# A change to a kernel

A Trainium2 kernel in raw Bass. Each change is traced through the code before it is run; then its result is given, and at the end why.

## The inputs

The reference program's inputs, by name, type and shape:

~~~text
x: float32 [32, 128, 128]
ctx_1024: float32 [32, 128, 128]
mask_BxS2_if1: int32 [32, 128]
mask_BxS2_ik1: int32 [32, 128]
L0_xattn_W0: float32 [128, 128]
L0_xattn_W1: float32 [128, 128]
L0_ffn_router_w: float32 [8, 128]
L0_ffn_w1: float32 [8, 512, 128]
L0_ffn_b1: float32 [8, 512]
L0_ffn_w2: float32 [8, 128, 512]
L0_ffn_b2: float32 [8, 128]
L1_xattn_Wq: float32 [128, 128]
L1_xattn_bq: float32 [128]
L1_xattn_Wk: float32 [128, 128]
L1_xattn_bk: float32 [128]
L1_xattn_Wv: float32 [128, 128]
L1_xattn_bv: float32 [128]
L1_xattn_Wp: float32 [128, 128]
L1_xattn_bp: float32 [128]
L1_ffn_router_w: float32 [8, 128]
L1_ffn_router_b: float32 [8]
L1_ffn_W: float32 [8, 128, 256]
L1_ffn_V: float32 [8, 128, 256]
L1_ffn_W_out: float32 [8, 256, 128]
L2_xattn_ln1_w: float32 [128]
L2_xattn_ln1_b: float32 [128]
L2_xattn_ln2_w: float32 [128]
L2_xattn_ln2_b: float32 [128]
L2_xattn_Wq: float32 [128, 1024]
L2_xattn_Wkv: float32 [128, 2048]
L2_xattn_Wo: float32 [1024, 128]
L2_ffn_gate_w: float32 [128, 8]
L2_ffn_gate_up_w: float32 [8, 128, 512]
L2_ffn_down_w: float32 [8, 256, 128]
L3_xattn_Wq_w: float32 [128, 128]
L3_xattn_Wq_b: float32 [128]
L3_xattn_Wk_w: float32 [128, 128]
L3_xattn_Wk_b: float32 [128]
L3_ffn_gate_w: float32 [128, 8]
L3_ffn_w1: float32 [8, 128, 512]
L3_ffn_b1: float32 [8, 512]
L3_ffn_w2: float32 [8, 512, 128]
L3_ffn_b2: float32 [8, 128]
~~~

## The kernel

This version passes the check below. Parts that the changes do not touch are left out, as marked.

~~~python
from contextlib import ExitStack
import itertools
import concourse.bass as bass
from concourse import mybir
import numpy as np
ALU = mybir.AluOpType
ACT = mybir.ActivationFunctionType
AX = mybir.AxisListType
F32 = mybir.dt.float32
BF16 = mybir.dt.bfloat16
I32 = mybir.dt.int32
U32 = mybir.dt.uint32
F32R = mybir.dt.float32r
F16 = mybir.dt.float16
P = 128
B = 32
G = 4
# ... lines 18 to 26 left out
SCATTERED = (0, 1, 2, 3)
KEPT = (0, 2, 3)
REGION = B * P + P
SLOTS = 8
# ... lines 31 to 57 left out
        self.counter.value = self.base + turns * len(self.names)
# ... lines 59 to 65 left out
        self.sem, self.value = sem, 0
# ... lines 67 to 77 left out
def build(nc, A, out):
    with ExitStack() as top:
# ... lines 80 to 94 left out
        XN = PAIRED[:, 0:B * P].rearrange("p (t d) -> p t d", d=P)
# ... lines 96 to 121 left out
        DEST = sb("pair_rows", [P, TILES_TOP2], U32)
# ... lines 123 to 126 left out
        tile_rows = sb("tile_rows", [P, SLOTS, P + 1])
# ... lines 128 to 139 left out
        ys = nc.dram_tensor("expert_rows", [2 * B * P + TILES_TOP2 * P, P], F32).ap()
# ... lines 141 to 146 left out
        W = 4
# ... lines 148 to 173 left out
        pairs_here = [counter(f"pairs_here{w}") for w in range(W)]
        sorted_in = [counter(f"sorted_in{i}") for i in range(SLOTS)]
        tile_loaded = [counter(f"tile_loaded{i}") for i in range(SLOTS)]
        tile_stored = [counter(f"tile_stored{i}") for i in range(SLOTS)]
        tile_scattered = [counter(f"tile_scattered{i}") for i in range(SLOTS)]
# ... lines 179 to 193 left out
        pairs_staged = counter("pairs_staged")
        pairs_combined = counter("pairs_combined")
# ... lines 196 to 244 left out
        def flat(ap):
            return ap.rearrange("p a d -> p (a d)")
# ... lines 247 to 310 left out
        dve_done.value, pool_done.value = 1, 4
# ... lines 312 to 314 left out
        def load_the_rest(sp, bsp, mbf, mraw):
            def load(dst, src, by_element=False, c=loaded):
                sp.dma_start(dst, src, allow_slow_non_contiguous=by_element).then_inc(c.sem, 16)
# ... lines 318 to 323 left out
            for name, width in BIAS_PARTS:
                at = BIAS_AT[name][0] // P
                src = A[name] if len(A[name].shape) == 1 else A[name].rearrange("e f -> (e f)")
                load(braw[:, at:at + width // P], src.rearrange("(p c) -> p c", p=P), c=split_raw)
# ... lines 328 to 362 left out
        rows_loaded.value, weights_b.value = 16, 32
# ... lines 364 to 394 left out
        def stats_of(dve, st, w, src):
            for j in range(G):
                dve.bn_stats(st["stats"][:, w * G + j, :], src(j))
        def known(dve, ch, st, w, src):
            stats_of(dve, st, w, src)
            ch.link()
            aggregate_stream(dve, st, w)
        def norm_rows(dve, ch, i, tail, st, src, dst, signal, free=None, begun=False):
# ... lines 403 to 405 left out
            for w in range(W):
                if free:
                    free(w)
                for j in range(G):
                    n = w * G + j
                    ins = dve.tensor_scalar(dst(w)(j), src(w)(j), st["mv"][:, n, 0:1], st["rstd"][:, n:n + 1],
# ... lines 412 to 424 left out
        def choose_turn(dve, ch, i, ix, hot=None, both=None):
            own = slice(i * N, (i + 1) * N)
# ... lines 427 to 453 left out
        def combine_stream(dve, ch, i, w, layer):
            if layer in SCATTERED:
                dve.wait_ge(pairs_here[w].sem, i * 16 + (pairs_here[w].value + 16))
# ... lines 457 to 495 left out
        def tail_dve(dve, ch, g, i, S, tl, logits_bank, hot=None):
# ... lines 497 to 516 left out
        def tail_pe(pe, i, S, tl, layer, turn_bank, logits_bank, behind=None):
# ... lines 518 to 534 left out
        def tail_act(act, g, i, S, tl, turn_bank, st, kept=None):
# ... lines 536 to 549 left out
        def carve(big, at, shape):
            n = int(np.prod(shape[1:]))
            v = big[:, at:at + n]
            return v.rearrange("p (a b) -> p a b", b=shape[2]) if len(shape) == 3 else v
        def turn_group(pe, bank_, src):
            for j in range(G):
                ins = pe.transpose(bank_[:, j * P:(j + 1) * P], src(j), ident[:, :])
# ... lines 557 to 562 left out
        mixes = [carve(SETB, g * G * KX, [P, G, KX]) for g in range(NG)]
        vx = [carve(SETB, (NG * KX + w * VX) * G, [P, G, VX]) for w in range(W)]
# ... lines 565 to 576 left out
        def load_rows(sp, layer, j, s, free):
            rows = xfirst if layer == 0 else xb
            at = sp.value_load(tile_base[0:1, bass.ds(j, 1)], min_val=0, max_val=E * REGION // P + SPARE_TILES - 1)
            if not isinstance(j, int) or j >= SLOTS:
                free()
            src = rows.rearrange("(t p) d -> t p d", p=P)[bass.ds(at, 1), :, :].rearrange("a p d -> (a p) d")
            sp.dma_start(tile_rows[:, s, :], src).then_inc(tile_loaded[s].sem, 16)
# ... lines 584 to 623 left out
        def spread_second(pool, i, w):
            pool.wait_ge(first_rows_spread[w].sem, (2 * i + 1) * 16 * G)
            at = slice(i * N + w * G, i * N + (w + 1) * G)
# ... lines 627 to 629 left out
        def attention_0():
            with ExitStack() as ph:
# ... lines 632 to 635 left out
                for w in range(W):
                    t = {"keys": carve(SETA1, w * 2 * G * P, [P, 2, G * P]), "cg": carve(SETA2, w * 2 * G * P, [P, G, P]),
                         "probsT": carve(SETA2, (2 * w + 1) * G * P, [P, G, P]), "u": sb_in(ph, "u_rows", [P, G, P]),
# ... lines 639 to 645 left out
                CX = [{"k": flat(t["probs"]), "u": t["u"], "red": carve(flat(t["xu"]), 0, [P, 2, G * 16]), "A": t["A"], "B": t["B"]} for t in T]
# ... lines 647 to 656 left out
                place = carve(flat(Y1[:, :, :]), 2704, [P, N, E])
                picked = carve(flat(Y1[:, :, :]), 3344, [P, 2 * N, E]).rearrange("p (k t) e -> p k t e", k=2)
# ... lines 659 to 662 left out
                scratch = carve(flat(Y1[:, :, :]), 1024, [P, 8, TILES_TOP2])
                marks = carve(flat(Y1[:, :, :]), 1024 + 8 * TILES_TOP2, [P, TILES_TOP2, E])
# ... lines 665 to 777 left out
                        count_group(pe, T[w]["B"], [hot[:, k, w * G:(w + 1) * G, :] for k in range(2)]).then_inc(first_places.sem, 1)
# ... lines 779 to 843 left out
                def _(act):
# ... lines 845 to 877 left out
                    for k, i in enumerate(WEIGHT_ORDER):
# ... lines 879 to 884 left out
                        else:
                            n, step = 256 if i == 17 else 512, HB if i < 8 else 512
                            dst = (SETA1, SETA2, flat(wsmall[:, 2:8, :]))[i // 8]
                            act.copy(dst[:, (i % 8) * step:(i % 8) * step + n], from_[:, 0:n]).then_inc(banks_kept.sem, 1)
# ... lines 889 to 891 left out
                    act.copy(carve(SETB, 0, [P, NG * G, KX])[:, :, VX:KX], ones_by_head.to_broadcast([P, NG * G, 16])).then_inc(ones_placed.sem, 1)
# ... lines 893 to 900 left out
                def _(dve):
                    ch = Chain(dve)
                    def body(w, i, S, t):
                        g, A_ = i * W + w, t["A"]
                        for h in range(2):
# ... lines 906 to 914 left out
                            for j in range(G):
                                dst, add = (t["u"][:, j, :], t["u"][:, j, :]) if h == 0 else (x_tile(g)(j), t["xu"][:, j, :])
                                ins = dve.scalar_tensor_tensor(dst, A_[:, j * P:(j + 1) * P], t["rinv"][:, h, j:j + 1], add, ALU.mult, ALU.add)
# ... lines 918 to 946 left out
                        dve.tensor_tensor(mixes[g][:, 3, 0:VX], t["B"][:, 0:VX], blocks[:, :], ALU.mult).then_inc(S.dve.sem, S.DVE.tick("kv_masked"))
                    def here(i, w):
                        dve.wait_ge(x_loaded[w].sem, i * 16 + 16)
                    def placed(i, w):
                        own, B_ = slice(w * G, (w + 1) * G), T[w]["B"]
# ... lines 952 to 1016 left out
        wqk = carve(SETA2, 2048, [P, HEADS, P])
        wvo = carve(SETA2, 0, [P, HEADS, P])
# ... lines 1019 to 1027 left out
        def route(layer, top, capacity):
            n_tiles = {0: TILES_TOP2, 1: TILES_CAP, 2: TILES_TOP2, 3: TILES_TOP1}[layer]
            with ExitStack() as ph:
# ... lines 1031 to 1173 left out
                def _(act):
# ... lines 1175 to 1179 left out
                    if layer == 1:
                        for i in range(MADE):
                            act.wait_ge(pe_done.sem, pv + 2 + i)
                            src = bank[2 + i % 5]
                            if i < 6:
                                act.copy(head_turned[:, i * 512:(i + 1) * 512], src[:, :]).then_inc(act_done.sem, 1)
                            else:
                                k = i - 6
                                dst = (wqk if k < 4 else wvo)[:, :, :].rearrange("p (q i r) d -> p q i r d", q=2, r=2)[:, k % 4 // 2, :, k % 2, :]
                                src = src[:, :].rearrange("p (i d) -> p i d", d=P)
                                ins = act.mul(dst, src, float(HD) ** -0.5) if k < 4 else act.copy(dst, src)
                                ins.then_inc(act_done.sem, 1)
                @block.tensor
                def _(pe):
# ... lines 1194 to 1196 left out
                    if layer == 1:
                        pe.wait_ge(weights_x.sem, 48)
                        for i in range(MADE):
# ... lines 1200 to 1202 left out
                            for j in range(4):
# ... lines 1204 to 1206 left out
                                else:
                                    k = i - 6
                                    h = 8 * (k % 4 // 2) + 2 * j + k % 2
                                    e = slice((h % 2) * HD, (h % 2 + 1) * HD)
# ... lines 1211 to 1233 left out
        def experts(layer):
# ... lines 1235 to 1241 left out
            UNROLL = SLOTS
            LAG = 6
            scatters = layer in SCATTERED
            kept = layer in KEPT
            arrived = tile_loaded if layer in KEPT else sorted_in
            expert_out = tile_scattered if scatters else tile_stored
            with ExitStack() as ph:
                xr = tile_rows
# ... lines 1250 to 1253 left out
                yo = sb_in(ph, "expert_rows_sb", [P, SLOTS, P])
# ... lines 1255 to 1265 left out
                            step(k, k % UNROLL)
                        return
                    for k in range(-2, 2):
                        step(k, k % UNROLL)
                    with eng.Fori(0, (n_tiles - 4) // UNROLL) as q:
                        for u in range(UNROLL):
                            step(q * UNROLL + (2 + u), (2 + u) % UNROLL)
                    for k in range(2 + (n_tiles - 4) // UNROLL * UNROLL, n_tiles + 1):
                        step(k, k % UNROLL)
                def in_slot(s):
                    return len(range(s, n_tiles, SLOTS))
                def exists(j):
                    return not isinstance(j, int) or 0 <= j < n_tiles
                def beyond(j, n):
                    return not isinstance(j, int) or j >= n
                def slot_is_free(eng, j, s):
                    if isinstance(j, int):
                        if j >= SLOTS:
                            eng.wait_ge(expert_out[s].sem, expert_out[s].value + 16 * (j // SLOTS))
                    else:
                        eng.wait_ge(expert_out[s].sem, (j - s) * (16 // SLOTS) + expert_out[s].value)
                def hidden_bank(s, half):
                    return bank[2 + 2 * (s % 2) + half]
                def expert_of(eng, j):
                    if fixed:
                        return j // 2
                    return eng.value_load(tile_expert[0:1, bass.ds(j, 1)], min_val=0, max_val=E - 1)
                def load_b2(eng):
                    eng.dma_start(b2[:, :], A[f"L{layer}_ffn_b2"].rearrange("(o e) f -> o (e f)", o=1).to_broadcast([P, E * P])).then_inc(b2_loaded.sem, 16)
                @block.sync
                def _(sp):
                    if not gated and not kept:
                        load_b2(sp)
                    def load_tile(j, s):
                        load_rows(sp, layer, j, s, lambda: slot_is_free(sp, j, s))
                    if kept:
                        for j in range(AHEAD, SLOTS):
# ... lines 1303 to 1308 stand in the diff
                                load_tile(q * SLOTS + u, u)
                        for j in range(n_tiles // SLOTS * SLOTS, n_tiles):
# ... lines 1311 to 1316 stand in the diff
                    if not scatters:
                        with sp.Fori(0, n_tiles // UNROLL) as q:
                            for u in range(UNROLL):
                                store(q * UNROLL + u, u)
                        for j in range(n_tiles // UNROLL * UNROLL, n_tiles):
                            store(j, j % SLOTS)
                        for s in range(SLOTS):
                            sp.wait_ge(expert_out[s].sem, expert_out[s].value + 16 * in_slot(s))
                @block.gpsimd
                def _(pool):
                    for j in range(n_tiles + LAG):
                        if j < n_tiles and not kept:
                            if j >= SLOTS:
                                pool.wait_ge(rows_turned.sem, j + (rows_turned.value - SLOTS + 1))
                            pool.indirect_dma_start(xr[:, j % SLOTS, 0:P], None, xn, bass.IndirectOffsetOnAxis(ap=SOURCE[:, j:j + 1], axis=0)).then_inc(sorted_in[j % SLOTS].sem, 16)
                        i = j - LAG
                        if scatters and i >= 0:
# ... lines 1334 to 1340 stand in the diff
                def _(pe):
                    if weights_here:
                        pe.wait_ge(weights_here.sem, weights_here.value)
                    def turn_rows(j, u):
                        if exists(j):
                            if isinstance(j, int):
                                pe.wait_ge(arrived[u].sem, arrived[u].value + 16 * (j // SLOTS + 1))
                            else:
                                pe.wait_ge(arrived[u].sem, (j - u) * (16 // SLOTS) + (arrived[u].value + 16))
                            pe.transpose(bank[u % 2][:, 0:P], xr[:, u, 0:P], ident[:, :]).then_inc(rows_turned.sem, 1)
                    def hidden(j, u):
                        if exists(j):
                            pe.wait_ge(rows_turned_kept.sem, j + (rows_turned_kept.value + 1))
                            if not fixed:
                                pe.wait_ge(weights_placed.sem, j + (weights_placed.value + 1))
                            for n in range(4):
                                c = (n + 2) % 4 if fixed else n
                                w = W1[:, (j // 2) * H1 + c * P:(j // 2) * H1 + (c + 1) * P] if fixed else w1[:, u % 4, c * P:(c + 1) * P]
                                ins = pe.matmul(hidden_bank(u, n // 2)[:, n % 2 * P:(n % 2 + 1) * P], w, xt[:, u % 2, :], start=True, stop=True)
                                if n % 2:
                                    ins.then_inc(hidden_made.sem, 1)
                    def rows_out(j, u):
                        if exists(j):
                            off = expert_of(pe, j) * (NC * P)
                            pe.wait_ge(hidden_kept.sem, j + (hidden_kept.value + 1))
                            if beyond(j, 2):
                                pe.wait_ge(expert_kept.sem, j + (expert_kept.value - 1))
                            out_ = bank[6 + u % 2]
                            for c in range(NC):
                                ins = pe.matmul(out_[:, 0:P], hidT[:, u % 2, c * P:(c + 1) * P], W2[:, bass.ds(off + c * P, P)],
                                                start=(c == 0), stop=(c == NC - 1))
                            ins.then_inc(expert_made.sem, 1)
                    def step(k, u):
                        turn_rows(k + 2, (u + 2) % SLOTS)
                        hidden(k + 1, (u + 1) % SLOTS)
                        rows_out(k, u)
                    run(pe, step)
                @block.scalar
                def _(act):
                    def step(k, u):
                        j, s = k + 1, (u + 1) % SLOTS
# ... lines 1382 to 1391 left out
                        j, s = k - 1, (u - 1) % SLOTS
# ... lines 1393 to 1398 left out
                    if fixed:
                        for whole, parts in HEAD_PARTS:
                            for n in range(QUARTERS):
                                own = slice(n * HEADS // QUARTERS, (n + 1) * HEADS // QUARTERS)
# ... lines 1403 to 1405 left out
                def _(dve):
# ... lines 1407 to 1413 left out
                    def step(k, u):
                        j, s = k - 1, (u - 1) % SLOTS
# ... lines 1416 to 1420 left out
                        j, s = k + 2, (u + 2) % SLOTS
# ... lines 1422 to 1433 left out
                        if fixed and exists(k):
                            if k < QUARTERS * len(HEAD_PARTS):
                                whole, parts = HEAD_PARTS[k // QUARTERS]
                                n = k % QUARTERS
                                own = slice(n * HEADS // QUARTERS, (n + 1) * HEADS // QUARTERS)
# ... lines 1439 to 1443 left out
                        half, last = n_tiles // 2, n_tiles - 4
                        if k < half:
                            for t in range(k * B // half, (k + 1) * B // half):
                                dve.bn_stats(ctx_stats[:, t, :], CT[:, t, :])
                        elif k < last:
                            if k == half:
                                ch.link()
                            for t in range((k - half) * B // (last - half), (k - half + 1) * B // (last - half)):
                                dve.bn_aggr(ctx_mv[:, t, :], ctx_stats[:, t, :])
                        elif k == last:
                            ch.link()
                            ch.link(dve.tensor_scalar(ctx_work[:, 1, :], ctx_mv[:, :, 1], EPS, None, ALU.add))
                            seed_scales(ch, dve, ctx_rstd[:, :], ctx_work)
                        else:
                            refine_scales(ch, dve, ctx_rstd[:, :], ctx_work)
                    run(dve, step)
            for c in (rows_turned, expert_made, rows_turned_kept, hidden_kept, expert_kept):
                c.value += n_tiles
            hidden_made.value += PARTS * n_tiles
            if gated:
                gates_kept.value += n_tiles
            else:
                b2_loaded.value += 16
            if not fixed:
                weights_placed.value += n_tiles
            for s in range(SLOTS):
                arrived[s].value += 16 * in_slot(s)
                expert_out[s].value += 16 * in_slot(s)
        def gather_group(pool, g, top):
            for t in range(g * G, (g + 1) * G):
                for k in range(top):
                    dst = (XN, Y1)[k]
                    pool.indirect_dma_start(dst[:, t, :], None, ys[0:TILES_TOP2 * P, :], bass.IndirectOffsetOnAxis(ap=POS[:, k, t:t + 1], axis=0)).then_inc(gathered[g % 2].sem, 16)
        def group_is_here(pool, g, top):
            pool.wait_ge(gathered[g % 2].sem, gathered[g % 2].value + 16 * G * top * (g // 2 + 1))
            pool.sem_inc(rows_here.sem, 1)
        def close_gathers(top):
# ... lines 1481 to 1496 stand in the diff
                    c.value += 16 * TURNS
            else:
                close_gathers(CHOICES[layer])
        def load_expert_weights(sp, layer):
            W1, W2 = (SETA1, SETA2) if layer in (0, 2) else (SETB1, SETB2)
            done = weights_a if layer in (0, 2) else weights_b
            w1v = W1[:, 0:E * H1].rearrange("p (e f) -> p e f", e=E)
            if layer == 1:
                srcs = [(w1v[:, :, 0:256], A["L1_ffn_W"].rearrange("e d f -> d e f")),
                        (w1v[:, :, 256:512], A["L1_ffn_V"].rearrange("e d f -> d e f")),
                        (W2[:, 0:E * 256].rearrange("p (c d) -> p c d", d=P), A["L1_ffn_W_out"].rearrange("e (c p) d -> p (e c) d", p=P))]
            elif layer == 2:
                srcs = [(w1v, A["L2_ffn_gate_up_w"].rearrange("e d f -> d e f"))]
            else:
                srcs = [(W1[:, :].rearrange("p (e f) -> p e f", f=HB)[:, :, 0:H1], A["L3_ffn_w1"].rearrange("e d f -> d e f")),
                        (W2[:, :].rearrange("p (c d) -> p c d", d=P), A["L3_ffn_w2"].rearrange("e (c p) d -> p (e c) d", p=P))]
            for dst, src in srcs:
                sp.dma_start(dst, src).then_inc(done.sem, 16)
            done.value += 16 * len(srcs)
        def combine_and_store(layer):
            with nc.Block() as block:
                if layer in SCATTERED:
                    @block.scalar
                    def _(act):
                        load_pairs(act, layer)
                else:
                    @block.gpsimd
                    def _(pool):
                        gather_turns(pool, layer)
                @block.vector
                def _(dve):
                    ch = Chain(dve)
                    with dve.Fori(0, TURNS) as i:
                        for w in range(W):
                            if layer in SCATTERED:
                                dve.wait_ge(pairs_here[w].sem, i * 16 + (pairs_here[w].value + 16))
                            else:
                                dve.wait_ge(rows_here.sem, i * W + (w + rows_here.value + 1))
                            combine(dve, ch, i * W + w, layer)
                            dve.sem_inc(combined.sem, 1)
                @block.sync
                def _(sp):
                    with sp.Fori(0, NG) as g:
                        sp.wait_ge(combined.sem, g + 1)
                        sp.dma_start(out[bass.ds(g * G, G), :, :].rearrange("t p d -> p t d"), group(X, g)).then_inc(stored.sem, 16)
                    sp.wait_ge(stored.sem, 16 * NG)
            close_rows(layer)
        def gather_turns(pool, layer):
            top = CHOICES[layer]
            for g in range(NG + 1):
                if g < NG:
                    gather_group(pool, g, top)
                if g >= 1:
                    group_is_here(pool, g - 1, top)
        def attention_1(layer_before):
            assert layer_before in SCATTERED
            with ExitStack() as ph:
                SS = streams(pe=["turn_u", "q", "turn_q", "out", "turn_o", "proj"],
                             act=["u_turned", "q_exp", "q_turned", "o_turned"],
                             dve=["u_normed", "q_less", "o"])
                T = []
                for w in range(W):
                    t = {"q": carve(SETA2, 2048 + w * G * P, [P, G * P]),
                         "u": sb_in(ph, "u_rows1", [P, G, P]), "uT": sb_in(ph, "u_turned1", [P, G, P]),
                         "qT": sb_in(ph, "q_turned", [P, G, P]),
                         "red": sb_in(ph, "head_sums", [P, 2, G * 16]), "dinv": sb_in(ph, "d_inv", [P, G, 32]),
                         "A": bank[2 * w], "B": bank[2 * w + 1]}
                    t["tl"] = tail_tiles(ph, t["u"], t["uT"], w)
                    T.append(t)
                st, st_tail = norm_tiles(ph), norm_tiles(ph)
                turn_ix = sb_in(ph, "turn_index1", [P, N, E], U32)
# ... lines 1568 to 1574 stand in the diff
                    sp.dma_start(head_raw[:, INNER:3 * INNER], A["L2_xattn_Wkv"]).then_inc(weights_x.sem, 16)
                    sp.dma_start(head_o.rearrange("p (c d) -> p c d", d=P), A["L2_xattn_Wo"].rearrange("(c p) d -> p c d", p=P)).then_inc(weights_x.sem, 16)
                    for S in SS:
                        sp.wait_ge(S.pe.sem, S.PE.at(TURNS - 1, "out"))
                    load_expert_weights(sp, 1)
                    sp.wait_ge(ctx_put_away.sem, 16)
                @block.vector
                def _(dve):
                    ch = Chain(dve)
                    def heads(ap):
                        return ap.rearrange("p (h c) -> p h c", c=8)
                    def wide(ap):
                        return ap.unsqueeze(2).to_broadcast([P, G * 16, 8])
                    def less_max(t, name, rows):
                        red = t["red"][:, 0, :].rearrange("p (j h) -> p j h", h=16)
                        ch.link(dve.tensor_reduce(red, rows, AX.X, ALU.max))
                        return dve.tensor_tensor(t[name].rearrange("p (j h c) -> p j h c", h=16, c=8), rows, red.unsqueeze(3).to_broadcast([P, G, 16, 8]), ALU.subtract)
                    def here(i, w):
                        combine_stream(dve, ch, i, w, layer_before)
                    def body(w, i, S, t):
                        g, A_, B_ = i * W + w, t["A"], t["B"]
                        dve.wait_ge(S.pe.sem, S.PE.at(i, "q"))
                        less_max(t, "q", A_.rearrange("p (j h c) -> p j h c", h=16, c=8)).then_inc(S.dve.sem, S.DVE.tick("q_less"))
                        yield
                        dve.wait_ge(S.pe.sem, S.PE.at(i, "out"))
                        three = A_[:, 0:3 * KX].rearrange("p (j c) -> p j c", c=KX)
                        dve.reciprocal(t["dinv"][:, 0:3, :], three[:, :, P:KX])
                        ch.link(dve.reciprocal(t["dinv"][:, 3, :], B_[:, P:KX]))
                        o, q = flat(t["u"][:, :, :]), t["q"].rearrange("p (j h c) -> p j h c", h=16, c=8)
                        dve.tensor_tensor(t["u"][:, 0:3, :].rearrange("p j (h c) -> p j h c", c=8), three[:, :, 0:P].rearrange("p j (h c) -> p j h c", c=8),
                                          t["dinv"][:, 0:3, 0:16].unsqueeze(3).to_broadcast([P, 3, 16, 8]), ALU.mult)
                        dve.tensor_tensor(heads(t["u"][:, 3, :]), heads(B_[:, 0:P]), t["dinv"][:, 3, 0:16].unsqueeze(2).to_broadcast([P, 16, 8]), ALU.mult)
                        ch.link(dve.tensor_tensor(q, q, t["dinv"][:, :, 16:32].unsqueeze(3).to_broadcast([P, G, 16, 8]), ALU.mult))
                        dve.tensor_tensor(o, o, t["q"], ALU.add).then_inc(S.dve.sem, S.DVE.tick("o"))
                        yield
                        dve.wait_ge(S.pe.sem, S.PE.at(i, "proj"))
                        ch.link(dve.tensor_tensor(flat(group(X, g)), flat(group(X, g)), A_[:, :], ALU.add))
# ... lines 1612 to 1634 left out
                def _(act):
                    def body(w, i, S, t):
                        g, B_ = i * W + w, t["B"]
                        def keep(step, name, dst):
                            act.wait_ge(S.pe.sem, S.PE.at(i, step))
                            act.copy(flat(t[dst][:, :, :]), B_[:, :]).then_inc(S.act.sem, S.ACT.tick(name))
# ... lines 1641 to 1694 left out
                close_rows(layer_before)
# ... lines 1696 to 1701 left out
        def attention_2(layer_before):
            assert layer_before in SCATTERED
            with ExitStack() as ph:
# ... lines 1705 to 1707 left out
                probs = carve(flat(XN[:, :, :]), 0, [P, 2 * 4, 256]).rearrange("p (s h) k -> p s h k", s=2)
                probsT = [sb_in(ph, f"probs_turned_{n}", [P, 2, 2, 512], F32R) for n in ("hi", "lo")]
                queries = [sb_in(ph, f"queries_{n}", [P, 2, 2, P], F32R) for n in ("hi", "lo")]
                mixed = [nc.alloc_sbuf_tensor_at(f"mixed_{n}", [P, 2, 4 * P], F32R, offset=PAIRED_AT + WORDS * at_) for n, at_ in (("hi", 2048), ("lo", 3072))]
                out_sums = carve(flat(Y1[:, :, :]), 20 * P + 2 * G * (P + 1), [P, 2 * P])
                nmax = sb_in(ph, "neg_max2", [P, 2, 4])
                sums = sb_in(ph, "sums2", [P, 2, 4])
                rinv = sb_in(ph, "rinv2", [P, 2, 4])
                staged = carve(flat(tile_rows[:, :, :]), 0, [P, 2 * G, P]).rearrange("p (j k) d -> p j k d", k=2)
                latents = sb_in(ph, "latents_normed", [P, G, P])
                context = sb_in(ph, "context_normed", [P, G, P])
                tails = [carve(flat(Y1[:, :, :]), 20 * P + k * G * (P + 1), [P, G, P + 1]) for k in range(2)]
                last_tails = [carve(flat(XN[:, :, :]), k * G * (P + 1), [P, G, P + 1]) for k in range(2)]
                tail_turned = sb_in(ph, "tail_turned2", [P, G, P])
                row_stats_, row_mv, row_rstd, row_work = (sb_in(ph, f"rows2_{n}", sh) for n, sh in (("stats", [P, 2, G, 6]), ("mv", [P, 2 * G, 2]), ("rstd", [P, 2 * G]), ("work", [P, 3, 2 * G])))
                scale_of = sb_in(ph, "scale_of_rows", [P, 2, B])
                group_scale = sb_in(ph, "group_scale", [P, 5, G])
                weighted = carve(flat(Y1[:, :, :]), 16 * P, [P, G, P])
                lg, mx, ix = sb_in(ph, "lg2", [P, G, E]), sb_in(ph, "mx2", [P, G, E]), sb_in(ph, "ix2", [P, G, E], U32)
                lg_f = flat(LG[:, :, :])
                hot = lg_f[:, 0:2 * G * E].rearrange("p (k j e) -> p k j e", k=2, e=E)
                both = lg_f[:, 64:80].bitcast(BF16)
                ends = lg_f[:, 176:184]
                place = lg_f[:, 184:216].rearrange("p (j e) -> p j e", e=E)
                spot_f = lg_f[:, 216:224].rearrange("p (k j) -> p k j", k=2)
                region = lg_f[:, 224:232]
                spots, last_spots = (flat(IX[:, :, :])[:, at_:at_ + 2 * G].bitcast(U32).rearrange("p (k j) -> p k j", k=2) for at_ in (0, 240))
                marks = carve(flat(XN[:, :, :]), 2048, [P, TILES_TOP2, E])
                scratch = carve(flat(XN[:, :, :]), 2048 + TILES_TOP2 * E, [P, 8, TILES_TOP2])
                UNITS = 4 * B
                PAIRS = B // 2
                CYCLE = 16
                FIRST, LAST = -3, UNITS + 1
                STEPS = LAST - FIRST + 1
                S_BANKS, T_BANK, Z_BANK, Q_BANK, Y_BANK = (0, 2), 4, 5, 6, 7
                PEs = Steps(pe_done, ["probs_turned_0", "scores", "queries", "probs_turned_1", "mixed", "out"])
                ACs = Steps(act_done, ["probs_hi_0", "mixed_hi", "queries_hi", "probs_hi_1", "exp"])
                D = Steps(dve_done, ["probs_lo_0", "inverse", "mixed_kept", "max", "queries_lo", "probs_lo_1"])
                SCALED = Steps(probs_scaled, ["scaled"])
                PARTS = ((0, 0), (0, 1), (1, 0))
# ... lines 1748 to 1759 stand in the diff
                    stage(2)
                    for n in range(3, NG):
                        stage(n)
                    place_pads(sp, range(E // 2), 0)
                    sp.wait_ge(pads_placed.sem, 16 * E)
                    sp.wait_ge(rows_spread.sem, 16 * 2 * G * NG)
                    load_first_tiles(sp, 2)
                def at(S, m, name):
                    return S.at(m - FIRST, name)
                def there(n):
                    return not isinstance(n, int) or 0 <= n < UNITS
                def norm_there(i):
                    return not isinstance(i, int) or 0 <= i < NG - 1
                def tail_there(i):
                    return not isinstance(i, int) or 1 <= i < NG
                def spread_there(i):
                    return not isinstance(i, int) or 2 <= i <= NG
                def sums_there(i, c):
                    return not isinstance(i, int) or 0 <= i * 2 + (0 if c == 3 else 1) - 1 < PAIRS - 1
                def next_pair_there(m, u):
                    return there(m + 8 - u)
                def side_bank(u):
                    return S_BANKS[1 - u % 2]
                def rows_bank(u):
                    return S_BANKS[1 - u % 2] + 1
                def half_rows(part, half):
                    return yrows[:, part, :].rearrange("p (r h q) -> p r h q", r=2, h=2)[:, :, half, :]
                def rows_of(n):
                    return last_tails if isinstance(n, int) and n == NG - 1 else tails
                def spots_of(n):
                    return last_spots if isinstance(n, int) and n == NG - 1 else spots
                def signal(eng, S, sem, name, ins):
                    (ins or eng.drain()).then_inc(sem.sem, S.tick(name))
                def all_steps(step):
                    def run(eng):
                        for m in range(FIRST, 2 * CYCLE):
                            step(eng, m // CYCLE, m % CYCLE)
                        with eng.Fori(2, NG - 1) as i:
# ... lines 1798 to 1808 left out
                def _(pool):
# ... lines 1810 to 1826 left out
                    def add_pairs(n, k):
# ... lines 1828 to 1830 left out
                        pool.tensor_tensor(weighted[:, :, :], staged[:, :, k, :], group_scale[:, 1 + k, :].unsqueeze(2).to_broadcast([P, G, P]), ALU.mult)
                        pool.drain()
                        return pool.tensor_tensor(X[:, at_, :], X[:, at_, :], weighted[:, :, :], ALU.add)
                    def scale_rows(n, half, dst):
                        at_, own = bass.ds(n * G, G), slice(half * G, (half + 1) * G)
                        pool.tensor_copy(group_scale[:, 3 + half, :], scale_of[:, half, at_])
                        pool.drain()
                        pool.tensor_tensor(dst[:, :, :], X[:, at_, :], row_mv[:, own, 0:1].to_broadcast([P, G, P]), ALU.subtract)
                        pool.drain()
                        return pool.tensor_tensor(dst[:, :, :], dst[:, :, :], group_scale[:, 3 + half, :].unsqueeze(2).to_broadcast([P, G, P]), ALU.mult)
                    def norm_part(n, c):
                        if c in (1, 2):
                            if c == 1:
                                pool.wait_ge(pairs_staged.sem, n * 16 + 16)
# ... lines 1845 to 1848 left out
                            if c == 2:
                                ins.then_inc(pairs_combined.sem, 1)
# ... lines 1851 to 2017 left out
                def keep_turned(act, n, bank_, src, dst, at_):
                    act.wait_ge(src.sem, n + 1)
                    act.activation(KVT[:, bass.ds(n * G, G), dst:dst + P], bank[bank_][:, :].rearrange("p (j d) -> p j d", d=P), ACT.Identity,
# ... lines 2021 to 2029 left out
                def act_step(act, i, c):
                    p, s, u, m = place_of(i, c)
                    par = u % 2
                    def keep(n, made, bank_, dst, name):
                        ins = None
                        if there(n):
                            act.wait_ge(pe_done.sem, at(PEs, m, made))
                            ins = act.copy(dst, bank[bank_][:, :])
# ... lines 2038 to 2054 left out
                    if c == 7 and (norm_there(i) or tail_there(i)):
                        roots(act, slice(0, 2 * G), i + 2)
# ... lines 2057 to 2128 left out
                def side_work(dve, ch, i, c):
                    if c == 3 and norm_there(i):
                        dve.wait_ge(pairs_combined.sem, i + 2)
# ... lines 2132 to 2203 left out
                def _(act):
                    act.preload_act_table_set("natural_log_exp_and_others")
                    keep_turned(act, 0, Q_BANK, context_turned, 0, 2)
                    roots(act, slice(0, 2 * G), 1)
                    keep_turned(act, 0, Z_BANK, latents_turned, P, 4)
                    all_steps(act_step)(act)
                    roots(act, slice(G, 2 * G), NG + 2)
# ... lines 2211 to 2215 left out
                def _(dve):
# ... lines 2217 to 2220 left out
                    dve.wait_ge(pairs_staged.sem, 16)
                    for k in range(2):
                        for j in range(G):
                            xt = x_tile(0)(j)
                            ins = dve.scalar_tensor_tensor(xt, staged[:, j, k, :], WT[:, k, j:j + 1], xt, ALU.mult, ALU.add)
                        ch.link()
                    dve.sem_inc(pairs_combined.sem, 1)
# ... lines 2228 to 2260 left out
                    mix(dve, ch)
                for c in (spread_known, roots_made):
                    c.value += NG + 2
                tables_made.value += 1
                for c in (PEs, ACs, D, SCALED):
                    c.close(STEPS)
                pool_done.value += 2 * PAIRS
                for c in (y_turned, y_hi, y_kept):
                    c.value += 2 * PAIRS
                y_added.value += PAIRS
                weights_a.value += 16
        def attention_3(layer_before):
            SCALE = float(P) ** -0.5
            with ExitStack() as ph:
                SS = streams(pe=["k", "turn_u", "q", "scores", "turn_p", "mixed"],
                             act=["k_kept", "u_turned", "q_kept", "exp", "p_turned"], dve=["u_normed", "max"])
                T = []
                for w in range(W):
                    t = {"kT": carve(SETA1, 2 * w * G * P, [P, G, P]), "qT": carve(SETA1, (2 * w + 1) * G * P, [P, G, P]),
                         "probs": carve(SETA2, 2 * w * G * P, [P, G, P]), "probsT": carve(SETA2, (2 * w + 1) * G * P, [P, G, P]),
                         "u": sb_in(ph, "u_rows3", [P, G, P]), "uT": sb_in(ph, "u_turned3", [P, G, P]),
                         "sums": sb_in(ph, "sums3", [P, G]), "nmax": sb_in(ph, "neg_max3", [P, G]), "rinv": sb_in(ph, "rinv3", [P, G]),
                         "A": bank[2 * w], "B": bank[2 * w + 1]}
                    t["tl"] = tail_tiles(ph, t["u"], t["uT"], w)
                    T.append(t)
                st, st_tail = norm_tiles(ph), norm_tiles(ph)
                hot = sb_in(ph, "hot3", [P, N, E], BF16)
                turn_ix = sb_in(ph, "turn_index3", [P, N, E], U32)
                place = sb_in(ph, "place3", [P, N, E])
                ends, region = sb_in(ph, "ends3", [P, E]), sb_in(ph, "region3", [P, E])
                spot_f = sb_in(ph, "spot3", [P, N])
                spots = flat(IX[:, :, :])[:, 168:168 + TURNS * N].bitcast(U32).rearrange("p (i t) -> p i t", i=TURNS)
                scratch = carve(flat(Y1[:, :, :]), 2048, [P, 8, TILES_TOP2])
                marks = carve(flat(Y1[:, :, :]), 2048 + 8 * TILES_TOP2, [P, TILES_TOP2, E])
                expo = carve(flat(Y1[:, :, :]), 1024, [P, B, E])
                mask_here = masks_loaded.value + 16
                block = ph.enter_context(nc.Block(no_gpsimd_drain=True))
# ... lines 2298 to 2304 stand in the diff
                    sp.wait_ge(rows_spread.sem, 16 * (2 * B + B))
                    load_first_tiles(sp, 3)
                @block.gpsimd
                def _(pool):
                    for i in range(TURNS):
                        for w in range(W):
                            pool.wait_ge(SS[w].act.sem, SS[w].ACT.at(i, "tail_kept"))
                            pool.wait_ge(positions_made.sem, NG + i * W + w + 1)
                            if i < TURNS - 1:
                                pool.wait_ge(SS[W - 1].act.sem, SS[W - 1].ACT.at(i + 1, ("u_turned", "q_kept", "exp", "p_turned")[w]))
                            for t in range(w * G, (w + 1) * G):
                                pool.indirect_dma_start(xb, bass.IndirectOffsetOnAxis(ap=spots[:, i, t:t + 1], axis=0), ROWS[:, i * N + t, :], None).then_inc(rows_spread.sem, 16)
                @block.tensor
                def _(pe):
                    def body(w, i, S, t):
                        g, A_, B_ = i * W + w, t["A"], t["B"]
                        pe.wait_ge(S.dve.sem, turn_before(S.DVE, i))
                        pe.matmul(A_[:, :], wsmall[:, 7, :], flat(group(CTT, g)), start=True, stop=True).then_inc(S.pe.sem, S.PE.tick("k"))
                        yield
                        if i and w == 0:
                            pe.wait_ge(turn_hots.sem, 2)
                            count_group(pe, T[W - 1]["B"], [hot[:, :, :]], N).then_inc(places_made.sem, W)
                        pe.wait_ge(S.dve.sem, S.DVE.at(i, "u_normed"))
                        if i and w == W - 1:
                            pe.wait_ge(turn_places_read.sem, 1)
                        turn_group(pe, B_, tile_in(t["u"])).then_inc(S.pe.sem, S.PE.tick("turn_u"))
                        yield
                        pe.wait_ge(S.act.sem, S.ACT.at(i, "u_turned"))
                        pe.matmul(B_[:, :], wsmall[:, 6, :], flat(t["uT"][:, :, :]), start=True, stop=True).then_inc(S.pe.sem, S.PE.tick("q"))
                        pe.matmul(A_[:, :], ones[0:1, :], mask[:, bass.ds(g * (G * P), G * P)], start=True, stop=False, skip_group_check=True)
                        yield
                        pe.wait_ge(S.act.sem, S.ACT.at(i, "q_kept"))
                        for j in range(G):
                            ins = pe.matmul(A_[:, j * P:(j + 1) * P], t["qT"][:, j, :], t["kT"][:, j, :], start=False, stop=True, skip_group_check=True)
                        ins.then_inc(S.pe.sem, S.PE.tick("scores"))
                        yield
                        pe.wait_ge(S.act.sem, S.ACT.at(i, "exp"))
# ... lines 2342 to 2352 left out
                        count_group(pe, T[w]["B"], [hot[:, w * G:(w + 1) * G, :]]).then_inc(places_made.sem, 1)
# ... lines 2354 to 2362 left out
                def _(act):
# ... lines 2364 to 2386 left out
                    def half_roots(half):
                        own = slice(2 * half * G, (2 * half + 2) * G)
# ... lines 2389 to 2409 left out
                def _(dve):
# ... lines 2411 to 2427 left out
                    def placed(i, w):
                        own, B_ = slice(w * G, (w + 1) * G), T[w]["B"]
# ... lines 2430 to 2443 left out
                    def half_spreads(i, half):
                        pair, own = range(2 * half, 2 * half + 2), slice(2 * half * G, (2 * half + 2) * G)
# ... lines 2446 to 2452 left out
                    def half_rows(i, half):
                        pair, own = range(2 * half, 2 * half + 2), slice(2 * half * G, (2 * half + 2) * G)
# ... lines 2455 to 2461 left out
                    def here(i, w):
                        combine_stream(dve, ch, i, w, layer_before)
# ... lines 2464 to 2500 left out
                close_rows(layer_before)
# ... lines 2502 to 2526 left out
~~~

## The check

Each version is built for the chip and then run in the instruction-level simulator with its race detector on. The run must end, and the outputs must be finite and agree with the reference within bounds. A version can fail by a data race, a semaphore race, a deadlock, NaN or inf, wrong values, a read of memory that it has not written, or a refusal by the build. The simulator fills memory that was never written with NaN and refuses most reads of bytes that still belong to an earlier tile.

## Change 1, to the kernel above

~~~diff
--- before.py
+++ after.py
@@ -1303,6 +1303,9 @@
                             load_tile(j, j)
                         if layer == 2:
                             sp.dma_start(flat(CTT[:, :, :]), ctx_turned_dram).then_inc(ctx_back.sem, 16)
+                    def rows_written():
+                        for s in range(SLOTS):
+                            sp.wait_ge(expert_out[s].sem, expert_out[s].value + 16 * in_slot(s))
                     if kept:
                         with sp.Fori(1, n_tiles // SLOTS) as q:
                             for u in range(SLOTS):
@@ -1311,6 +1314,12 @@
                             load_tile(j, j % SLOTS)
                         if layer == 2:
                             sp.wait_ge(ctx_back.sem, 16)
+                    if layer in (0, 2):
+                        rows_written()
+                        load_pairs_of(sp, layer, 0)
+                    if layer == 1:
+                        rows_written()
+                        stage_pairs(sp, 0)
                     def store(j, s):
                         sp.wait_ge(expert_kept.sem, j + (expert_kept.value + 1))
                         sp.dma_start(tile_of(ys, j), yo[:, s, :]).then_inc(expert_out[s].sem, 16)
@@ -1334,7 +1343,7 @@
                             pool.wait_ge(expert_kept.sem, i + (expert_kept.value + 1))
                             to = xr[:, i % SLOTS, P:P + 1].bitcast(U32) if kept else DEST[:, i:i + 1]
                             pool.indirect_dma_start(ys, bass.IndirectOffsetOnAxis(ap=to, axis=0), yo[:, i % SLOTS, :], None).then_inc(expert_out[i % SLOTS].sem, 16)
-                    if scatters:
+                    if layer == 3:
                         for s in range(SLOTS):
                             pool.wait_ge(expert_out[s].sem, expert_out[s].value + 16 * in_slot(s))
                 @block.tensor
@@ -1481,16 +1490,22 @@
             for c in gathered:
                 c.value += 16 * G * top * NG // 2
             rows_here.value += NG
-        def load_pairs(sp, layer):
+        def load_pairs_of(sp, layer, i):
             top = CHOICES[layer]
             dst = YY if top == 2 else XN
             src = ys[0:top * B * P, :].rearrange("(t p k) d -> p t k d", p=P, k=2) if top == 2 else ys[0:B * P, :].rearrange("(t p) d -> p t d", p=P)
+            for w in range(W):
+                if i:
+                    sp.wait_ge(pairs_here[w].sem, pairs_here[w].value + 16 * i)
+                at = slice((i * W + w) * G, (i * W + w + 1) * G)
+                sp.dma_start(dst[:, at], src[:, at]).then_inc(pairs_here[w].sem, 16)
+        def load_pairs(sp, layer):
             for i in range(TURNS):
-                for w in range(W):
-                    if i:
-                        sp.wait_ge(pairs_here[w].sem, pairs_here[w].value + 16 * i)
-                    at = slice((i * W + w) * G, (i * W + w + 1) * G)
-                    sp.dma_start(dst[:, at], src[:, at]).then_inc(pairs_here[w].sem, 16)
+                load_pairs_of(sp, layer, i)
+        def stage_pairs(sp, n):
+            staged = carve(flat(tile_rows[:, :, :]), 0, [P, 2 * G, P]).rearrange("p (j k) d -> p j k d", k=2)
+            pair_rows = ys[0:2 * B * P, :].rearrange("(t p k) d -> p t k d", p=P, k=2)
+            sp.dma_start(staged[:, :, :, :], pair_rows[:, n * G:(n + 1) * G]).then_inc(pairs_staged.sem, 16)
         def close_rows(layer):
             if layer in SCATTERED:
                 for c in pairs_here:
@@ -1568,7 +1583,7 @@
                 block = ph.enter_context(nc.Block(no_gpsimd_drain=True))
                 @block.sync
                 def _(sp):
-                    load_pairs(sp, layer_before)
+                    load_pairs_of(sp, layer_before, 1)
                     sp.dma_start(ctx_turned_dram, flat(CTT[:, :, :])).then_inc(ctx_put_away.sem, 16)
                     sp.wait_ge(SS[W - 1].dve.sem, SS[W - 1].DVE.at(TURNS - 1, "u_normed"))
                     sp.dma_start(head_raw[:, 0:INNER], A["L2_xattn_Wq"]).then_inc(weights_x.sem, 16)
@@ -1748,12 +1763,9 @@
                 block = ph.enter_context(nc.Block(no_gpsimd_drain=True))
                 @block.sync
                 def _(sp):
-                    pair_rows = ys[0:2 * B * P, :].rearrange("(t p k) d -> p t k d", p=P, k=2)
                     def stage(n):
-                        if n:
-                            sp.wait_ge(pairs_combined.sem, n)
-                        sp.dma_start(staged[:, :, :, :], pair_rows[:, n * G:(n + 1) * G]).then_inc(pairs_staged.sem, 16)
-                    stage(0)
+                        sp.wait_ge(pairs_combined.sem, n)
+                        stage_pairs(sp, n)
                     stage(1)
                     load_expert_weights(sp, 2)
                     sp.dma_start(flat(Y1[:, 0:16, :]).rearrange("p (c d) -> p c d", d=P), A["L2_ffn_down_w"].rearrange("e (c p) d -> p (e c) d", p=P)).then_inc(weights_a.sem, 16)
@@ -2298,7 +2310,7 @@
                 @block.sync
                 def _(sp):
                     sp.dma_start(mask[:, :], mask_dram[1:2, :]).then_inc(masks_loaded.sem, 16)
-                    load_pairs(sp, layer_before)
+                    load_pairs_of(sp, layer_before, 1)
                     load_expert_weights(sp, 3)
                     place_pads(sp, range(E // 2), 1)
                     sp.wait_ge(pads_placed.sem, 2 * 16 * E)
~~~

### Trace

**Step 1. The hunks in order.**
- Hunk 1 (experts, sp): defines `rows_written()`, a wait by sp on all eight `expert_out[s]`.
- Hunk 2 (experts, sp): after the tile loads, layers 0 and 2 wait, then issue `load_pairs_of(sp, layer, 0)` (reads `ys`, writes `YY`, increments `pairs_here`). Layer 1 waits, then issues `stage_pairs(sp, 0)` (writes `tile_rows`, increments `pairs_staged`).
- Hunk 3 (experts, pool): the closing wait on `expert_out` stays for layer 3 only.
- Hunk 4: `load_pairs` is split by turn, and `stage_pairs` is added.
- Hunk 5 (attention_1, sp): only turn 1 is loaded.
- Hunk 6 (attention_2, sp): `stage(0)` is removed and `stage(n)` always waits for `pairs_combined`.
- Hunk 7 (attention_3, sp): only turn 1 is loaded.

**Step 2. Are all pieces still loaded, once each?** Four streams of four tiles make a turn of 16. With B = 32 there are two turns: tiles 0–15 in turn 0 and 16–31 in turn 1. Turn 0 is issued in experts(0) for attention_1 and in experts(2) for attention_3, and each attention issues turn 1. After layer 3, `combine_and_store` runs `load_pairs` on the scalar queue, which loops over both turns, and no `load_pairs_of` is called in experts(3). Group 0 for attention_2 is staged in experts(1), and `stage(1)`, `stage(2)` and `range(3, NG)` cover 1–7. Nothing is loaded twice.

**Step 3. Counter values.** `pairs_here[w].value` moves in `close_rows`, by `16 * TURNS` = 32. With base v, turn 0 raises it to v+16. Turn 1 first runs `sp.wait_ge(pairs_here[w].sem, pairs_here[w].value + 16 * i)`, v+16, so its DMA is issued after turn 0's sixteen increments are all in. The Trainium skill, on why a DMA counts by 16, warns that two DMAs in flight on one semaphore can fill each other's count. Here that wait keeps one in flight per stream. The reader waits for `i * 16 + (pairs_here[w].value + 16)`: v+16, then v+32. The base does not move between experts(0) and attention_1, since `close_rows(layer_before)` stands at the end of the attention.

**Step 4. pairs_staged.** Group 0 brings it to 16. The vector engine waits for 16, combines, then runs `dve.sem_inc(pairs_combined.sem, 1)`. `stage(1)` waits for 1, so its increments start after that reader has passed. For a middle trip, pool waits `n * 16 + 16`; at n = 3 that is 64, the sum of groups 0 to 3. At n = 7 it is 128. Dropping `if n:` changes nothing, because `stage` is no longer called with 0.

**Step 5. Do the early reads of `ys` see every scattered row?** Each scatter does `.then_inc(expert_out[i % SLOTS].sem, 16)`. The pool loop runs j to `n_tiles + LAG - 1`, so i reaches n_tiles-1 and slot s receives `16 * in_slot(s)`. `rows_written` asks for base plus exactly that. The base is raised only after the block is traced: `expert_out[s].value += 16 * in_slot(s)`. The full count of the slot means every DMA of that slot has landed. Both new reads follow the wait on the sp queue. All layers are in `SCATTERED`, so `expert_out` is `tile_scattered` in both places.

**Step 6. Could sp wait for ever?** In layers 0 and 2, sp has issued every tile load before `rows_written`; the loops `Fori(1, n_tiles // SLOTS)` and the remainder precede it, and `ctx_back` is its own DMA. In layer 1, sp has no tile loads, because pool gathers into `xr`, and `if not scatters` is false, so no store follows. Pool needs `rows_turned` and `expert_kept`, neither of which comes from the added instructions. The chain ends.

**Step 7. The staging write into `tile_rows` in layer 1.** `staged` is [P, 8, 128], 1024 words of the 1032 in `tile_rows`, so it lies across all eight slots. Who still uses those? The gathers write `xr[:, s, 0:P]`, and the PE reads with `pe.transpose(bank[u % 2][:, 0:P], xr[:, u, 0:P], ...)` after `arrived[u]`. A tile's scatter follows `expert_kept`, which follows `expert_made`, `hidden_kept`, `hidden_made`, `rows_turned_kept`, and so its transpose. For the last tile in each slot, the scatter's completion comes after the gather and the transpose. Layer 1 scatters by `DEST[:, i:i + 1]`, not by column P of a slot. The write is ordered behind all of these. The vector engine's context work may still run; the printed lines show it and the scalar engine's head work on `CT`, `ctx_*` and head buffers, whose full addresses are left out, and no `tile_rows`.

**Step 8. The pair write into `YY`.** `YY`'s definition is left out; `XN` is the first half of `PAIRED`, and attention_2 keeps layer 2's second weights in `Y1[:, 0:16, :]`. Suppose the write reached those weights while matmuls read them. `rows_out` increments `expert_made` at its last matmul, and the last scatter needs the `expert_kept` that comes from it. Even the last read of `W2` is therefore behind sp's wait. Attention_2's last `XN` tails are scatter sources, but that block's sp waits `rows_spread` for `16 * 2 * G * NG` before loading tiles. In layer 0, the printed experts code names no `XN` or `Y1`: the gather with `xn` is under `not kept`, and W1 and W2 are placed as `SETA1`, `SETA2`.

**Step 9. Waits that left with pool.** Pool's closing waits kept its block from ending before its scatters landed. For layers 0–2 sp now holds the same count in the same block, so nothing past the block's end meets an unfinished scatter, given that the block joins its engines. Slot reuse, `slot_is_free`, is separate and untouched. Layer 3 keeps pool's wait; there sp only defines the function.

**Step 10. A DMA in flight over the block's end.** The pair and staging loads are not awaited in experts. Their first consumers do wait: `combine_stream` on `pairs_here[w]`, and attention_2's vector stream on `pairs_staged` 16. Attention_1's printed scratch lies in `SETA2` and phase tiles. Attention_3 carves from `Y1` at words 1024 and 2048, as it did while turn 0 was already loading at its start. If the `t p k d` order in `src` is `YY`'s layout, turn 0 is 16·2·128 = 4096 words, the `XN` half, clear of `Y1`.

**Step 11. Build and names.** `load_pairs_of` and `stage_pairs` are defined after `experts` but are looked up when it is called. `pair_rows` was used only inside the old `stage`. The DMA shapes are the old ones, DRAM to SBUF on sp.

**Step 12. Weighing.** No printed line gives a fault. The riskiest access is the staging write over all slots of `tile_rows` in experts(1), closed by `sp.wait_ge(expert_out[s].sem, expert_out[s].value + 16 * in_slot(s))`. What remains open is a left-out user of `PAIRED` or `tile_rows` late in experts. The forecast is a pass.

Verdict before the run: it passes the check (chance of passing: 86 in 100).

### Result

The version passed the check. It also gave the right result on a Trainium2 chip.

## Why change 1 passed

A near version failed with a data race:

~~~text
RaceCondition: Single-core race (core 0)
WRITE(tile_rows) without proper synchronization with prior op WRITE(tile_rows) that updates pairs_staged to 16, but this WRITE only waited on pairs_staged >= 0. Both are SDMA packets (numbered per (queue, engine) ring, over the whole run, in the order their producers registered them): prior is packets on HWDGE queue of SP (qSPDynamicHW) engines 0,1,2,3,4,5,6,7,8,9,10,11,12,13,14,15 (#155 on engine 0); current is packets on HWDGE queue of SP (qSPDynamicHW) engines 0,1,2,3,4,5,6,7,8,9,10,11,12,13,14,15 (#156 on engine 0): same ring (engine 0), but no packet from #155 up to (not including) #156 c [cut]
[cut]
~~~

From that version to this one:

~~~diff
--- before.py
+++ after.py
@@ -1320,6 +1320,5 @@
                     if layer == 1:
                         rows_written()
-                        for n in range(2):
-                            stage_pairs(sp, n)
+                        stage_pairs(sp, 0)
                     def store(j, s):
                         sp.wait_ge(expert_kept.sem, j + (expert_kept.value + 1))
@@ -1768,4 +1767,5 @@
                         sp.wait_ge(pairs_combined.sem, n)
                         stage_pairs(sp, n)
+                    stage(1)
                     load_expert_weights(sp, 2)
                     sp.dma_start(flat(Y1[:, 0:16, :]).rearrange("p (c d) -> p c d", d=P), A["L2_ffn_down_w"].rearrange("e (c p) d -> p (e c) d", p=P)).then_inc(weights_a.sem, 16)
~~~

`staged` is one buffer, words 0 to 1023 of `tile_rows`, and every group of pairs goes into it. Moving group 0 into the layer 1 experts puts a write there while the slots may still be in use, and leaves a second write to follow from the next block.

The first risk is closed by `rows_written()`: sp waits on every slot's `expert_out` at its full count. Each scatter waits for `expert_kept`, which lies downstream of that slot's transpose.

The second is closed by `sp.wait_ge(pairs_combined.sem, n)` in front of `stage_pairs(sp, n)`. Group 1 is issued only after the vector engine has waited for `pairs_staged` 16, read group 0 and run `dve.sem_inc(pairs_combined.sem, 1)`.

The near version ran `for n in range(2): stage_pairs(sp, n)` in the experts block and had no `stage(1)`. Its second DMA had no wait between it and the first, hence "only waited on pairs_staged >= 0" for two writes of `tile_rows`, packets #155 and #156 on the same ring. The rule is in the message and in the Trainium skill's DMA page: one queue or engine does not order two DMAs; the completion semaphore does.

The trace in hindsight. The forecast was right. Steps 4 and 7 decided it: step 4 orders group 1's write behind group 0's reader through `pairs_combined`, and step 7 orders group 0's write behind the last gather, transpose and scatter of each slot. The counts hold on recount: 1024 of 1032 words, `pairs_staged` 64 at n = 3 and 128 at n = 7, `pairs_here` v+16 then v+32.

Steps 7, 8 and 10 rested partly on left-out lines: the address of `YY`, and who else uses `PAIRED` late in the experts. The pass settles that doubt for the simulator; on the chip, the right result is one observation and does not prove the ordering.

To carry over. When a DMA load is hoisted into an earlier block, check that each later load into the same buffer still waits for the reader of the one before, since sharing a queue does not order the two writes; and check that the hoisted load waits for the buffer's last users.
